# A change to a kernel

A Trainium2 kernel in raw Bass. Each change is traced through the code before it is run; then its result is given, and at the end why.

## The kernel

This version passes the check below. Parts that the changes do not touch are left out, as marked.

~~~python
import math
from contextlib import ExitStack
import concourse.bass as bass
from concourse import mybir
F32 = mybir.dt.float32
F16 = mybir.dt.float16
BF16 = mybir.dt.bfloat16
I32 = mybir.dt.int32
U32 = mybir.dt.uint32
ALU = mybir.AluOpType
ACT = mybir.ActivationFunctionType
AX_X = mybir.AxisListType.X
P = 128
HEADS, HD = 16, 8
EXPERTS, TOP = 8, 2
LN_EPS = 1e-5
NORM_EPS = 1e-6
COS_CAP = 1e8
TINY = 1e-30
W1_SCALE = 16.0
def decoder_layer(nc, x, xT, ctxT, w_qkvT, w_oT, w_xvT, b_v, w_tT, b_t, gate_w, w1, b1T, w2, b2, out):
    T = x.shape[0]
    TILES = T // P
    PAIRS = TILES // 2
    CD, XH = ctxT.shape[0], w_tT.shape[1]
    FF = w1.shape[2]
# ... lines 27 to 33 stand in the diff
    LEFT = 2
    EARLY = (TOP * 2 * P * (PAIRS - LEFT) - EXPERTS * (ET - 1) + ET - 1) // ET
# ... lines 36 to 41 stand in the diff
    x_rows = nc.dram_tensor("x_rows", (EXPERTS * CAP + DUMMIES * ET, ROW), F32, kind="Internal").ap()
    y_rows = nc.dram_tensor("y_rows", (TOP * T + PADS * P, P), F32, kind="Internal").ap()
    with ExitStack() as ctx:
        def sb(name, shape, dt=F32):
            return ctx.enter_context(nc.sbuf_tensor(name, shape, dt))
        def sem(name):
            return ctx.enter_context(nc.semaphore(name))
        wqkv = sb("wqkv", [P, 3 * P])
        wo = sb("wo", [P, P])
        wxv = sb("wxv", [P, XH])
        bv = sb("bv", [XH, 1])
        wt = sb("wt", [CD, XH])
        bt = sb("bt", [XH, 1])
        gw = sb("gw", [P, EXPERTS])
        ctx_sb = sb("ctx_sb", [CD, T])
        w1_raw = sb("w1_raw", [P, EXPERTS * FF])
        w1_hi = sb("w1_hi", [P, EXPERTS * FF], F16)
# ... lines 59 to 65 left out
        before = sb("before", [P, P], BF16)
# ... lines 67 to 73 left out
        iota_ei = sb("iota_ei", [P, EXPERTS], I32)
        base_ei = sb("base_ei", [P, EXPERTS], I32)
        iota_ji = sb("iota_ji", [P, SLOTS], I32)
        returns = sb("returns", [P, TILES, TOP], I32)
        pick = sb("pick", [TILES, TILES, P])
        padding = sb("padding", [P, PADS, ROW])
        tT = sb("tT", [XH, T])
        tsq = sb("tsq", [XH, T])
# ... lines 82 to 84 left out
        itn_row = sb("itn_row", [P, T])
# ... lines 86 to 119 left out
        share = sb("share", [P, 2, TOP])
        gsum = sb("gsum", [P, 2])
        rgsum = sb("rgsum", [P, 2])
        onehot = sb("onehot", [P, 2 * TOP, EXPERTS])
# ... lines 124 to 127 left out
        placed = sb("placed", [P, 2 * TOP, EXPERTS])
        rowi = [sb(f"rowi{p}", [P, 2 * TOP], I32) for p in range(3)]
        pay = [sb(f"pay{p}", [P, 2, TOP, ROW]) for p in range(3)]
        cnt_i = sb("cnt_i", [P, EXPERTS], I32)
        cup_i = sb("cup_i", [P, EXPERTS], I32)
        nt_i = sb("nt_i", [P, EXPERTS], I32)
# ... lines 134 to 146 left out
        row_i = sb("row_i", [P, SLOTS], I32)
        e_i = sb("e_i", [P, SLOTS], I32)
        def cut_up(buffer, width):
            flat = buffer[:, :, :].rearrange("p t c -> p (t c)")
            return [flat[:, r * 2 * width:(r + 1) * 2 * width].rearrange("p (t c) -> p t c", t=2) for r in range(RING)]
        xrow = cut_up(kv, ROW)
        y_sb = cut_up(prod, P)
        ridx = [sb(f"ridx{r}", [P, 2], I32) for r in range(RING)]
        wrow = [sb(f"wrow{r}", [P, 2]) for r in range(RING)]
        ysum = sb("ysum", [P, 2, P])
        xeT = [sb(f"xeT{r}", [P, 2 * ET], F16) for r in range(2)]
        g_sb = [sb(f"g_sb{r}", [P, FC * ET]) for r in range(2)]
        y_in = sb("y_in", [P, TOP, TILES, P])
# ... lines 160 to 166 left out
        ps = ctx.enter_context(nc.psum_tensor("ps", [P, 8, 512], F32))
        bank = [ps[:, b, :] for b in range(8)]
# ... lines 169 to 171 left out
        HB = [[bank[2 * h + f // 2][:, f % 2 * ET:(f % 2 + 1) * ET] for f in range(FC)] for h in range(2)]
        XB = [bank[4], bank[5]]
        YB = [bank[6], bank[7]]
        def early(j):
            return isinstance(j, int) and j < EARLY
        def x_bank(j, r):
            return bank[0] if early(j) else XB[r % 2]
        def y_bank(j, r):
            return bank[1] if early(j) else YB[r % 2]
        def h_bank(j, r):
            return HB[1] if early(j) else HB[(r - EARLY + 1) % 2]
        def dots_of(m):
            return TR if isinstance(m, int) and m == PAIRS - 1 else DOT
        def y_of(m):
            return bank[0] if isinstance(m, int) and m == PAIRS - 1 else MM
        ld_wqkv, ld_w, ld_ctx, ld_big, ld_w1 = sem("ld_wqkv"), sem("ld_w"), sem("ld_ctx"), sem("ld_big"), sem("ld_w1")
        ld_x = [sem(f"ld_x{p}") for p in range(2)]
        ld_xT = [sem(f"ld_xT{p}") for p in range(2)]
        consts, vconsts = sem("consts"), sem("vconsts")
        tproj, tread, tnorm, tn2_ok, itn_ok, itnT_ps, itnT_ok, itnrow_ps, itnrow_ok = (
            sem(n) for n in ("tproj", "tread", "tnorm", "tn2_ok", "itn_ok", "itnT_ps", "itnT_ok", "itnrow_ps", "itnrow_ok"))
        w1hi_ok, w1lo_ok = sem("w1hi_ok"), sem("w1lo_ok")
# ... lines 194 to 198 left out
        dot_ps, vn2_ok, ivn_ok, dot_read, x2_ok, x2T_ps, x2T_ok = (
            sem(n) for n in ("dot_ps", "vn2_ok", "ivn_ok", "dot_read", "x2_ok", "x2T_ps", "x2T_ok"))
        gate_ps, gdif_ok, gexp_ok, member_ok, macc_ok, pos_ps, pos_read, row_ok = (
            sem(n) for n in ("gate_ps", "gdif_ok", "gexp_ok", "member_ok", "macc_ok", "pos_ps", "pos_read", "row_ok"))
        apart, w_ok, msum_ok, share_ok = sem("apart"), sem("w_ok"), sem("msum_ok"), sem("share_ok")
# ... lines 204 to 207 left out
        cnt_read, table_ok, tsteps = sem("cnt_read"), sem("table_ok"), sem("tsteps")
        filled = [sem(f"filled{p}") for p in range(2)]
        spare_ok = sem("spare_ok")
        ld_row = [sem(f"ld_row{r}") for r in range(RING)]
        xe_ps, xehi_ok, xe_ok, ridx_ok, wrow_ok, h_ps, g_ok, y2_ps, y2_ok, yw_ok = (
            sem(n) for n in ("xe_ps", "xehi_ok", "xe_ok", "ridx_ok", "wrow_ok", "h_ps", "g_ok", "y2_ps", "y2_ok", "yw_ok"))
        returned = [sem(f"returned{r}") for r in range(RING)]
        GROUPS = [(0, 3), (3, 7), (7, 11), (11, 14), (14, TILES)]
        ld_y = [sem(f"ld_y{q}") for q in range(len(GROUPS))]
        assert GROUPS[-1] == (TILES - 2, TILES)
        z_ok = sem("z_ok")
        o_last = sem("o_last")
        zsteps, mv3_ok, ve3_ok, rstd3_ok, nmr3_ok, o_ok, stored = (
            sem(n) for n in ("zsteps", "mv3_ok", "ve3_ok", "rstd3_ok", "nmr3_ok", "o_ok", "stored"))
        CONSTS = 17
        VCONSTS = 5
        SPLIT_AT = {1: range(0, EXPERTS // 2), 2: range(EXPERTS // 2, EXPERTS)}
# ... lines 225 to 231 stand in the diff
            for n in range(3):
                step(n, n % 2, n // 2, True, True, n >= 1, n >= 2, False)
            with eng.Fori(1, (PAIRS - 2) // 2) as i:
                step(2 * i + 1, 1, i, True, True, True, True, True)
                step(2 * i + 2, 0, i + 1, True, True, True, True, True)
            step(PAIRS - 1, 1, PAIRS // 2 - 1, False, True, True, True, True)
        def at(n, k):
            return isinstance(n, int) and n == k
        def expert_tiles(eng, step, behind=0):
            first = -(-EARLY // RING)
            for j in range(EARLY, first * RING):
                step(j, j // RING, j % RING)
            with eng.Fori(first, SLOTS // RING) as i:
                for r in range(RING):
                    step(RING * i + r, i, r)
            for j in range(SLOTS // RING * RING, SLOTS + behind):
                step(j, j // RING, j % RING)
        def near(j, i, r, d):
            return j + d, i + (r + d) // RING, (r + d) % RING
        def there(j):
            return not isinstance(j, int) or 0 <= j < SLOTS
        def norm_events(n):
            return n if not isinstance(n, int) or n < PAIRS else n + 1
        def wait_apart(eng, *pairs):
            for s, value in pairs:
                at_least(eng, s, value)
            eng.sem_inc(apart, 1)
        def at_least(eng, s, value):
            if not isinstance(value, int) or value > 0:
                eng.wait_ge(s, value)
        def row_of(eng, j):
            return eng.value_load(row_i[0:1, bass.ds(j, 1)], min_val=0, max_val=SPARE)
        def outer_operands(p, t, d0, ds):
            k = phi[p][:, t, P:2 * P].rearrange("p (h d o) -> p d h o", d=HD, o=1)[:, d0:d0 + ds, :, :]
            v = v_sb[:, t, :].rearrange("p (o h e) -> p o h e", o=1, e=HD)
            o = kv[:, t, d0 * P:(d0 + ds) * P].rearrange("p (d h e) -> p d h e", d=ds, e=HD)
            return k.broadcast_to([P, ds, HEADS, HD]), v.broadcast_to([P, ds, HEADS, HD]), o
        def load_results(eng, k):
            for r in range(RING):
                eng.wait_ge(returned[r], 2 * 16 * len(range(r, SLOTS, RING)))
            for q, (t0, t1) in enumerate(GROUPS):
                eng.dma_start(y_in[:, k, t0:t1, :], y_dram[:, k, t0:t1, :]).then_inc(ld_y[q], 16)
        block = ctx.enter_context(nc.Block())
        @block.sync
        def _(sp):
            def load_xT(n, p):
                at_least(sp, qkv_ps, n - 1)
                sp.dma_start(xT_sb[p][:, :], xT_dram[:, n, :]).then_inc(ld_xT[p], 16)
            def load_x(n, p):
                at_least(sp, y_read, n - 1)
                sp.dma_start(x_sb[p][:, :, :], x_dram[:, n, :, :]).then_inc(ld_x[p], 16)
# ... lines 283 to 292 stand in the diff
            for dst, src in ((wo, w_oT), (wxv, w_xvT), (bv, b_v), (gw, gate_w)):
                sp.dma_start(dst[:, :], src).then_inc(ld_w, 16)
            sp.dma_start(w1_raw[:, :].rearrange("p (e f) -> p e f", e=EXPERTS),
                         w1.rearrange("e d f -> d e f")).then_inc(ld_w1, 16)
            sp.dma_start(w2_sb[:, :].rearrange("p (a d) -> p a d", d=P),
                         w2.rearrange("e (c p) d -> p (e c) d", p=P)).then_inc(ld_big, 16)
            sp.dma_start(b1_sb[:, :], b1T).then_inc(ld_big, 16)
            sp.dma_start(b2_sb[:, :], b2.rearrange("(a e) d -> a (e d)", a=1).broadcast_to([P, EXPERTS * P])).then_inc(ld_big, 16)
            def step(n, p, h, s0, s1, s2, s3, s4):
                if s0 and not at(n, 0):
# ... lines 303 to 331 stand in the diff
            expert_tiles(sp, load_row)
            load_results(sp, 0)
            for q, (t0, t1) in enumerate(GROUPS):
                sp.wait_ge(o_ok, min(t1, TILES - 1))
                if t1 == TILES:
                    sp.wait_ge(o_last, 1)
                sp.dma_start(out_dram[:, t0:t1, :], o_sb[:, t0:t1, :]).then_inc(stored, 16)
            sp.wait_ge(stored, 16 * len(GROUPS))
        @block.gpsimd
        def _(pool):
            pool.memset(ident[:, :], 0.0).then_inc(consts, 1)
            pool.memset(upto[:, :], 1.0).then_inc(consts, 1)
            pool.memset(before[:, :], 1.0).then_inc(consts, 1)
            pool.memset(ones[:, :], 1.0).then_inc(consts, 1)
            pool.memset(half[:, :], -0.5).then_inc(consts, 1)
            pool.memset(euler[:, :], math.e).then_inc(consts, 1)
            pool.wait_ge(consts, 6)
            pool.affine_select(out=ident[:, :], in_=ident[:, :], compare_op=ALU.not_equal, fill=1.0, base=0,
                               pattern=[[-1, P]], channel_multiplier=1).then_inc(consts, 1)
            pool.affine_select(out=upto[:, :], in_=upto[:, :], compare_op=ALU.is_ge, fill=0.0, base=0,
                               pattern=[[1, P]], channel_multiplier=-1).then_inc(consts, 1)
            pool.affine_select(out=before[:, :], in_=before[:, :], compare_op=ALU.is_gt, fill=0.0, base=0,
                               pattern=[[1, P]], channel_multiplier=-1).then_inc(consts, 1)
            pool.memset(pick[:, :, :], 1.0).then_inc(consts, 1)
            pool.memset(padding[:, :, :], 0.0).then_inc(consts, 1)
# ... lines 357 to 364 stand in the diff
            pool.iota(iota_ji[:, :], [[1, SLOTS]], base=0, channel_multiplier=0).then_inc(consts, 1)
            def inverse_norms():
                pool.wait_ge(tn2_ok, 1)
                pool.tensor_tensor(itn[:, :], tn2[:, :], half[:, :], ALU.pow).then_inc(itn_ok, 1)
            def rstd_of(n, first, second):
                lo, hi = 0 if first else 2, 4 if second else 2
                k = norm_events(n) if second else n
                if first:
                    pool.wait_ge(mv1_ok, 2 * n)
                if second:
                    pool.wait_ge(mv2_ok, 2 * (n - 1))
                wait_apart(pool, (nmr_ok, k - 1), (x1_ok, 2 * (n - 1)), (x2_ok, 2 * (n - 2)))
                pool.tensor_scalar(ve[:, lo:hi], mv[:, lo:hi, 1], LN_EPS, None, ALU.add).then_inc(ve_ok, 1)
                pool.wait_ge(ve_ok, k)
                pool.tensor_tensor(rstd[:, lo:hi], ve[:, lo:hi], half[:, 0:hi - lo], ALU.pow).then_inc(rstd_ok, 1)
            def ivn_of(m):
                pool.wait_ge(vn2_ok, m + 1)
                pool.tensor_tensor(ivn[:, :], vn2[:, :], half[:, 0:2], ALU.pow).then_inc(ivn_ok, 1)
            def sent_before(m, p, h):
# ... lines 384 to 390 stand in the diff
            def exp_of(m):
                pool.wait_ge(gdif_ok, m + 1)
                at_least(pool, w_ok, m)
                pool.tensor_tensor(share[:, :, 1], euler[:, :], gdif[:, :], ALU.pow).then_inc(gexp_ok, 1)
            pool.wait_ge(consts, CONSTS)
            pool.dma_start(y_rows[TOP * T:TOP * T + P, :], ident[:, :]).then_inc(scattered[1], 16)
            pool.sem_inc(sent, 1)
            def step(n, p, h, s0, s1, s2, s3, s4):
                if at(n, 1):
                    inverse_norms()
                if s3:
                    ivn_of(n - 2)
                if s2:
                    rstd_of(n, s2, s3)
                if s4:
                    sent_before(n - 3, 1 - p, h - 2 + p)
                    scatter(n - 3, 1 - p, h - 2 + p, 1 - p)
            pipeline(pool, step)
            L = PAIRS - 1
            rstd_of(PAIRS, True, False)
            ivn_of(L - 1)
# ... lines 412 to 419 stand in the diff
            exp_of(L)
            scatter(L - 1, 0, L // 2, 0, [1])
            scatter(L, 1, L // 2, 2)
            def give_back(j, i, r):
                wait_apart(pool, (yw_ok, 2 * (j + 1)), (ridx_ok, j + 1))
                for t in range(2):
                    pool.indirect_dma_start(y_rows, bass.IndirectOffsetOnAxis(ap=ridx[r][:, t:t + 1], axis=0),
                                            y_sb[r][:, t, :], None).then_inc(returned[r], 16)
            for j in range(EARLY):
                give_back(j, j // RING, j % RING)
            expert_tiles(pool, give_back)
            for q, (t0, t1) in enumerate(GROUPS):
                pool.wait_ge(mv3_ok, t1)
                pool.tensor_scalar(ve3[:, t0:t1], mv3[:, t0:t1, 1], TOP * TOP * LN_EPS, None, ALU.add).then_inc(ve3_ok, 1)
                pool.wait_ge(ve3_ok, q + 1)
                pool.tensor_tensor(rstd3[:, t0:t1], ve3[:, t0:t1], half[:, 0:t1 - t0], ALU.pow).then_inc(rstd3_ok, 1)
        @block.tensor
        def _(pe):
            def ctx_project():
                pe.wait_ge(ld_ctx, 16 * CTX_LOADS)
                for c in range(T // 512):
                    pe.matmul(bank[4 + c][0:XH, :], wt[:, :], ctx_sb[:, c * 512:(c + 1) * 512],
                              start=True, stop=True).then_inc(tproj, 1)
            def ctx_norms():
                pe.wait_ge(tread, 2 * (T // 512))
# ... lines 445 to 447 left out
            def ctx_turn():
                pe.wait_ge(itn_ok, 1)
                pe.wait_ge(consts, CONSTS)
                pe.transpose(DOT[0:TILES, 0:P], itn[:, :], ident[:, :]).then_inc(itnT_ps, 1)
            def ctx_row(c):
                pe.wait_ge(itnT_ok, 1)
                at_least(pe, itnrow_ok, c - 1)
# ... lines 455 to 458 left out
            def project(n, p, h):
                if at(n, 0):
                    pe.wait_ge(ld_wqkv, 16)
                pe.wait_ge(ld_xT[p], 16 * (h + 1))
                at_least(pe, qkv_read, 3 * n)
                at_least(pe, kcum_read, n)
# ... lines 465 to 467 left out
            def cum_k(n, p):
                if at(n, 0):
                    pe.wait_ge(consts, 9)
# ... lines 471 to 475 left out
            def cum_kv(n, u):
                pe.wait_ge(kv_ok, 2 * n + u // 2 + 1)
                at_least(pe, prod_ok, 4 * n + u - 1)
                pe.matmul(CUM[u % 2][:, :], upto[:, :], kv[:, u // 2, (u % 2) * 512:(u % 2 + 1) * 512],
                          start=True, stop=True).then_inc(cum_ps, 1)
            def attend(m, t):
                pe.wait_ge(prod_ok, 4 * m + 2 * t + 2)
                at_least(pe, oT_ok, m)
# ... lines 484 to 487 left out
            def out_proj(m):
                pe.wait_ge(oT_ok, m + 1)
                if not at(m, PAIRS - 1):
                    at_least(pe, vT_ok, 2 * m)
# ... lines 492 to 494 left out
            def turn_x1(m, p):
                pe.wait_ge(x1_ok, 2 * (m + 1))
                if not at(m, PAIRS - 1):
                    at_least(pe, dot_read, m)
# ... lines 499 to 501 left out
            def cross_v(m, turned):
                pe.wait_ge(x1T_ok, m + 1)
                pe.wait_ge(y_read, min(m + 1, PAIRS - 1) if isinstance(m, int) else m + 1)
                if turned:
                    at_least(pe, x2T_ok, m)
                pe.matmul(MM[0:XH, 0:2 * P], wxv[:, :], x1T[:, :], start=True, stop=True).then_inc(vT_ps, 1)
            def cross_dots(m):
                pe.wait_ge(vT_ok, 2 * (m + 1))
                for t in range(2):
                    pe.matmul(dots_of(m)[:, 2 * P + t:2 * P + t + 1], vsq[:, t * P:(t + 1) * P], ones[0:XH, 0:1], start=True, stop=True)
                    last = pe.matmul(dots_of(m)[:, t * P:(t + 1) * P], vT[:, t * P:(t + 1) * P],
                                     tT[:, bass.ds(2 * P * m + t * P, P)], start=True, stop=True)
                last.then_inc(dot_ps, 1)
            def turn_x2(m, q):
                pe.wait_ge(x2_ok, 2 * (m + 1))
                pe.wait_ge(vT_ok, 2 * PAIRS if at(m, PAIRS - 2) or at(m, PAIRS - 1) else 2 * (m + 1))
                pe.wait_ge(y_read, min(m + 2, PAIRS - 1) if isinstance(m, int) else m + 2)
# ... lines 519 to 521 left out
            def gate(m):
                pe.wait_ge(x2T_ok, m + 1)
                pe.wait_ge(pos_read, m + 1)
                if at(m, PAIRS - LEFT):
                    pe.wait_ge(cnt_read, 1)
                for t in range(2):
                    last = pe.matmul(GATE[:, t * EXPERTS:(t + 1) * EXPERTS], x2T[:, t * P:(t + 1) * P], gw[:, :],
                                     start=True, stop=True)
                last.then_inc(gate_ps, 1)
            def positions(m, p):
                pe.wait_ge(member_ok, m + 1)
                pe.wait_ge(macc_ok, m + 1)
                for t in range(2):
                    o = GATE[:, (2 + t) * EXPERTS:(3 + t) * EXPERTS]
                    pe.matmul(o, before[:, :], member[p][:, t, :], start=True, stop=False)
                    if t == 1:
                        pe.matmul(o, ones16[:, :], member[p][:, 0, :], start=False, stop=False)
                    last = pe.matmul(o, ones16[:, :], macc[p][:, :], start=False, stop=True)
                if at(m, PAIRS - LEFT - 1) or at(m, PAIRS - 1):
                    pe.wait_ge(macc_ok, m + 2)
                    last = pe.matmul(GATE[:, 4 * EXPERTS:5 * EXPERTS], ones16[:, :], macc[1 - p][:, :], start=True, stop=True)
                last.then_inc(pos_ps, 1)
            def step(n, p, h, s0, s1, s2, s3, s4):
                if at(n, 1):
                    pe.wait_ge(ld_w, 16 * W_LOADS)
                if at(n, 2):
# ... lines 548 to 560 left out
                if s4:
                    gate(n - 3)
                if at(n, 1):
# ... lines 564 to 568 left out
                if at(n, 1):
# ... lines 570 to 572 left out
                if at(n, 1):
# ... lines 574 to 576 left out
                if at(n, 0):
# ... lines 578 to 580 left out
                if s4:
                    positions(n - 3, 1 - p)
                if at(n, 1):
# ... lines 584 to 586 left out
                if at(n, 1):
# ... lines 588 to 590 left out
            project(0, 0, 0)
            ctx_project()
            pipeline(pe, step)
            L = PAIRS - 1
            attend(L, 0)
            attend(L, 1)
            turn_x2(L - 2, 1)
            turn_x1(L - 1, 0)
            out_proj(L)
            gate(L - 2)
            cross_v(L - 1, True)
            cross_dots(L - 1)
            positions(L - 2, 1)
            turn_x1(L, 1)
            cross_v(L, False)
            cross_dots(L)
            turn_x2(L - 1, 0)
# ... lines 608 to 619 stand in the diff
                    pe.wait_ge(y_read, PAIRS)
                elif at(j, EARLY):
                    pe.wait_ge(dot_read, PAIRS)
                    pe.wait_ge(x2T_ok, PAIRS)
                else:
                    at_least(pe, xe_ok, j if early(j) else j - 1)
                for t in range(2):
                    last = pe.transpose(x_bank(j, r)[:, t * P:(t + 1) * P], xrow[r][:, t, 0:P], ident[:, :])
                last.then_inc(xe_ps, 1)
            def expert_of(j):
                return pe.value_load(e_i[0:1, bass.ds(j, 1)], min_val=0, max_val=EXPERTS - 1)
            def layer1(j, i, r, e):
                pe.wait_ge(xe_ok, j + 1)
                at_least(pe, g_ok, FC * (j if early(j) or at(j, EARLY) else j - 1))
                if at(j, EARLY + 1):
                    pe.wait_ge(y2_ok, EARLY)
                for f in range(FC):
                    o = h_bank(j, r)[f]
                    hi = w1_hi[:, bass.ds(e * FF + f * P, P)]
                    pe.matmul(o, hi, xeT[r % 2][:, 0:ET], start=True, stop=False)
                    pe.matmul(o, hi, xeT[r % 2][:, ET:2 * ET], start=False, stop=False)
                    last = pe.matmul(o, w1_lo[:, bass.ds(e * FF + f * P, P)], xeT[r % 2][:, 0:ET], start=False, stop=True)
                last.then_inc(h_ps, 1)
            def layer2(j, i, r, e):
                pe.wait_ge(g_ok, FC * (j + 1))
                if at(j, 0):
                    pe.wait_ge(kcum_read, PAIRS)
                if at(j, EARLY):
                    pe.wait_ge(cnt_read, 2)
                    pe.wait_ge(pos_read, PAIRS + 1)
                at_least(pe, y2_ok, j if early(j) else j - 1)
                for t in range(2):
                    for f in range(FC):
                        g = g_sb[r % 2][:, f * ET + t * P:f * ET + (t + 1) * P]
                        last = pe.matmul(y_bank(j, r)[:, t * P:(t + 1) * P], g, w2_sb[:, bass.ds(e * FF + f * P, P)],
                                         start=(f == 0), stop=(f == FC - 1))
                last.then_inc(y2_ps, 1)
            experts = [None] * RING
            def expert_tile(j, i, r):
                if there(j + 1):
                    turn_rows(*near(j, i, r, 1))
                if there(j):
                    experts[r] = expert_of(j)
                    layer1(j, i, r, experts[r])
# ... lines 664 to 676 stand in the diff
                if j:
                    layer2(j - 1, (j - 1) // RING, (j - 1) % RING, experts[(j - 1) % RING])
            expert_tiles(pe, expert_tile, behind=1)
        @block.scalar
        def _(act):
            act.dma_start(wqkv[:, :], w_qkvT).then_inc(ld_wqkv, 16)
            act.preload_act_table(ACT.Exp)
            act.dma_start(ctx_sb[:, :], ctxT).then_inc(ld_ctx, 16)
            act.dma_start(wt[:, :], w_tT).then_inc(ld_ctx, 16)
            act.dma_start(bt[:, :], b_t).then_inc(ld_ctx, 16)
            def ctx_out():
                act.wait_ge(ld_ctx, 16 * CTX_LOADS)
                for c in range(T // 512):
                    act.wait_ge(tproj, c + 1)
                    cols = slice(c * 512, (c + 1) * 512)
                    act.activation(tT[:, cols], bank[4 + c][0:XH, :], ACT.Identity, bias=bt[:, :]).then_inc(tread, 1)
                    act.activation(tsq[:, cols], bank[4 + c][0:XH, :], ACT.Square, bias=bt[:, :]).then_inc(tread, 1)
# ... lines 694 to 699 left out
            def qkv_out(n):
                act.wait_ge(qkv_ps, n + 1)
                at_least(act, phi_ok, n)
                act.activation(e_qk[:, :, :], QKV[:, :, 0:2 * P], ACT.Exp).then_inc(qkv_read, 1)
                act.activation(r_qk[:, :, :], QKV[:, :, 0:2 * P], ACT.Relu).then_inc(qkv_read, 1)
                at_least(act, kv_ok, 2 * n)
                act.activation(v_sb[:, :, :], QKV[:, :, 2 * P:3 * P], ACT.Copy).then_inc(qkv_read, 1)
            def oT_out(m):
                act.wait_ge(oT_ps, 2 * (m + 1))
                at_least(act, y_ps, m)
                act.activation(oT[:, :], TR[:, 0:2 * P], ACT.Copy).then_inc(oT_ok, 1)
            def norm1(m, p):
                act.wait_ge(nmr_ok, m + 1)
                act.wait_ge(rstd_ok, m + 1)
                at_least(act, r2_ok, m - 1)
# ... lines 715 to 717 left out
            def x1T_out(m):
                act.wait_ge(x1T_ps, m + 1)
                at_least(act, vT_ps, m)
                act.activation(x1T[:, :], dots_of(m)[:, 0:2 * P], ACT.Copy).then_inc(x1T_ok, 1)
            def v_out(m):
                act.wait_ge(vT_ps, m + 1)
                at_least(act, dot_ps, m)
                act.activation(vT[:, :], MM[0:XH, 0:2 * P], ACT.Identity, bias=bv[:, :]).then_inc(vT_ok, 1)
                act.activation(vsq[:, :], MM[0:XH, 0:2 * P], ACT.Square, bias=bv[:, :]).then_inc(vT_ok, 1)
            def norm2(m, p, q):
                k = m + 2 if not isinstance(m, int) or m < PAIRS - 2 else m + 3
# ... lines 729 to 732 left out
                for t in range(2):
                    act.activation(pay[q][:, t, :, 0:P],
                                   r2[p][:, t, :].rearrange("p (a c) -> p a c", a=1).broadcast_to([P, TOP, P]),
                                   ACT.Identity, bias=nmr[:, 2 + t:3 + t], scale=rstd[:, 2 + t:3 + t]).then_inc(x2_ok, 1)
# ... lines 737 to 739 left out
            def gate_exp(m):
                act.wait_ge(gdif_ok, m + 1)
                at_least(act, w_ok, m)
                act.activation(share[:, :, 1], gdif[:, :], ACT.Exp).then_inc(gexp_ok, 1)
            def cosine_scale(m):
                act.wait_ge(ivn_ok, m + 1)
                for t in range(2):
                    act.activation(wcos[:, t, :], itn_row[:, bass.ds(2 * P * m + t * P, P)], ACT.Copy,
                                   scale=ivn[:, t:t + 1]).then_inc(wcos_ok, 1)
            def high_w1(e):
                if at(e, 0):
                    act.wait_ge(ld_w1, 16)
                cols = slice(e * FF, (e + 1) * FF)
                act.activation(w1_hi[:, cols], w1_raw[:, cols], ACT.Copy, scale=W1_SCALE).then_inc(w1hi_ok, 1)
            def step(n, p, h, s0, s1, s2, s3, s4):
# ... lines 755 to 761 left out
                if isinstance(n, int) and n in SPLIT_AT:
# ... lines 763 to 766 left out
                if at(n, 1):
# ... lines 768 to 771 left out
                if at(n, 1):
# ... lines 773 to 775 left out
                if at(n, 1):
# ... lines 777 to 785 left out
            L = PAIRS - 1
# ... lines 787 to 801 left out
            act.wait_ge(table_ok, 2)
            act.wait_ge(ld_big, 16 * BIG_LOADS)
            def take_high(j, i, r):
                act.wait_ge(xe_ps, j + 1)
                at_least(act, h_ps, j - 1)
                act.activation(xeT[r % 2][:, 0:ET], x_bank(j, r)[:, 0:ET], ACT.Copy).then_inc(xehi_ok, 1)
            def gelu(j, i, r):
                e = act.value_load(e_i[0:1, bass.ds(j, 1)], min_val=0, max_val=EXPERTS - 1)
                act.wait_ge(h_ps, j + 1)
                at_least(act, y2_ps, j - 1)
                for f in range(FC):
                    act.activation(g_sb[r % 2][:, f * ET:(f + 1) * ET], h_bank(j, r)[f], ACT.Gelu,
                                   bias=b1_sb[:, bass.ds(e * FC + f, 1)], scale=1.0 / W1_SCALE).then_inc(g_ok, 1)
            def expert_tile(j, i, r):
                if there(j + 1):
                    take_high(*near(j, i, r, 1))
                gelu(j, i, r)
            take_high(0, 0, 0)
            for j in range(EARLY):
                if j + 1 < EARLY:
                    take_high(j + 1, (j + 1) // RING, (j + 1) % RING)
                gelu(j, j // RING, j % RING)
            act.wait_ge(table_ok, 4)
            take_high(EARLY, EARLY // RING, EARLY % RING)
# ... lines 826 to 834 left out
        def _(dve):
# ... lines 836 to 838 left out
            dve.memset(ones16[:, :], 1.0).then_inc(vconsts, 1)
# ... lines 840 to 844 left out
            def more_constants():
                dve.wait_ge(consts, CONSTS)
                dve.tensor_copy(ident16[:, :], ident[:, :]).then_inc(vconsts, 1)
                dve.tensor_copy(iota_e[:, :], iota_ei[:, :]).then_inc(vconsts, 1)
                dve.tensor_copy(base_e[:, :], base_ei[:, :]).then_inc(vconsts, 1)
                dve.tensor_scalar(iota_j[:, :], iota_ji[:, :], float(ET), None, ALU.mult).then_inc(vconsts, 1)
                dve.wait_ge(vconsts, VCONSTS)
# ... lines 852 to 882 left out
            def weigh(n, u):
# ... lines 884 to 887 left out
                if half_u == 0 and not at(n, 0):
# ... lines 889 to 893 left out
            def residual1(m, p, h):
                dve.wait_ge(y_ps, m + 1)
                dve.wait_ge(ld_x[p], 16 * (h + 1))
                at_least(dve, x1_ok, 2 * m)
# ... lines 898 to 906 left out
            def shifts(n, first, second):
                lo, hi = 0 if first else 2, 4 if second else 2
                dve.wait_ge(rstd_ok, norm_events(n) if second else n)
                if first:
# ... lines 911 to 915 left out
            def split_w1(e):
                cols = slice(e * FF, (e + 1) * FF)
                dve.wait_ge(w1hi_ok, e + 1)
                dve.scalar_tensor_tensor(out=w1_lo[:, cols], in0=w1_raw[:, cols], scalar=W1_SCALE, in1=w1_hi[:, cols],
                                         op0=ALU.mult, op1=ALU.subtract).then_inc(w1lo_ok, 1)
# ... lines 921 to 928 left out
            def residual2(m, p):
                dve.wait_ge(dot_read, m + 1)
                dve.wait_ge(x1_ok, 2 * (m + 1))
                at_least(dve, x2_ok, 2 * (m - 1))
# ... lines 933 to 951 left out
            def gate_onehot(m):
                dve.wait_ge(gate_in, G * m + 4)
                dve.tensor_tensor(
                    onehot[:, :, :].rearrange("p (t k) e -> p t k e", k=TOP),
                    iota_e[:, :].rearrange("p (a b e) -> p a b e", a=1, b=1).broadcast_to([P, 2, TOP, EXPERTS]),
                    idx8[:, :, 0:TOP].rearrange("p t (k o) -> p t k o", o=1).broadcast_to([P, 2, TOP, EXPERTS]),
# ... lines 958 to 964 left out
            def gate_members(m, p):
                dve.wait_ge(gate_in, G * m + 5)
                hot = onehot[:, :, :].rearrange("p (t k) e -> p t k e", k=TOP)
                dve.tensor_tensor(member[p][:, :, :], hot[:, :, 0, :], hot[:, :, 1, :], ALU.add).then_inc(member_ok, 1)
            def gate_weights(m, q):
                dve.wait_ge(gate_in, G * m + 7)
                dve.scalar_tensor_tensor(out=pay[q][:, :, :, WEIGHT], in0=share[:, :, :], scalar=float(TOP),
                                         in1=rgsum[:, :].rearrange("p (t o) -> p t o", o=1).broadcast_to([P, 2, TOP]),
                                         op0=ALU.mult, op1=ALU.mult).then_inc(w_ok, 1)
# ... lines 974 to 979 left out
            def return_rows(m, q):
                if q < 2:
                    dve.wait_ge(sent, m + 1)
                dve.tensor_copy(pay[q][:, :, :, RETURN].bitcast(I32), returns[:, bass.ds(2 * m, 2), :]).then_inc(returns_ok, 1)
# ... lines 984 to 988 left out
            def row_pick(m):
                dve.wait_ge(pos_read, m + 2)
                dve.tensor_tensor(
                    placed[:, :, :].rearrange("p (t k) e -> p t k e", k=TOP),
                    onehot[:, :, :].rearrange("p (t k) e -> p t k e", k=TOP),
                    place[:, :, :].rearrange("p t (o e) -> p t o e", o=1).broadcast_to([P, 2, TOP, EXPERTS]),
                    ALU.mult).then_inc(row_in, 1)
            def row_index(m, q):
                dve.wait_ge(row_in, m + 1)
                with nc.allow_low_precision(reason="row numbers are whole and below 2**24"):
                    dve.tensor_reduce(rowi[q][:, :], placed[:, :, :], AX_X, ALU.add).then_inc(row_ok, 1)
            def step(n, p, h, s0, s1, s2, s3, s4):
                m2, m3, m4 = n - 1, n - 2, n - 3
                if at(n, 1):
# ... lines 1003 to 1020 left out
                if at(n, 0):
# ... lines 1022 to 1032 left out
                if isinstance(n, int) and n in SPLIT_AT:
# ... lines 1034 to 1063 left out
            def count_out():
                dve.tensor_copy(cnt_i[:, :], GATE[:, 4 * EXPERTS:5 * EXPERTS]).then_inc(cnt_read, 1)
            def plan(k, j0, j1, last):
# ... lines 1067 to 1070 left out
                if last:
                    blocks = cup_i
                    link(tsteps, s + 1, dve.tensor_scalar(cup_i[:, :], cnt_i[:, :], float(ET - 1), None, ALU.add))
                else:
                    dve.sem_inc(tsteps, 1)
                link(tsteps, s + 2, dve.tensor_scalar(nt_i[:, :], blocks[:, :], ET.bit_length() - 1, None, ALU.logical_shift_right))
                link(tsteps, s + 3, dve.tensor_scalar(full[:, :], nt_i[:, :], float(ET), None, ALU.mult))
# ... lines 1078 to 1082 left out
                link(tsteps, s + 7, dve.scalar_tensor_tensor(out=jump[:, :], in0=used[:, 1:EXPERTS + 1], scalar=float(CAP), in1=full[:, :],
# ... lines 1084 to 1091 left out
                dve.tensor_scalar(row_i[:, j0:j1], row_j[:, 0:n], float(SPARE), None, ALU.min).then_inc(table_ok, 1)
                dve.tensor_scalar(e_i[:, j0:j1], ej[:, 0:n], float(EXPERTS - 1), None, ALU.min).then_inc(table_ok, 1)
# ... lines 1094 to 1096 left out
                link(tsteps, s + 13, dve.tensor_scalar(room[:, :], lower[:, :], -1.0, float(ET * n), ALU.mult, ALU.add))
# ... lines 1098 to 1101 left out
            def gate_choice(m, p):
                gate_top(m)
                gate_gap(m)
                gate_index(m)
                gate_onehot(m)
                gate_members(m, p)
                members_sum(m, p)
                members_count(m, p)
            def gate_share(m, q):
                gate_sum(m)
                gate_inverse(m)
                gate_weights(m, q)
            def rows(m, q):
                row_base(m)
                row_pick(m)
                row_index(m, q)
# ... lines 1118 to 1123 left out
            L = PAIRS - 1
            residual1(L, 1, L // 2)
            stats1(L, 0)
            stats1(L, 1)
            moments1(PAIRS)
            return_rows(L - 2, 1)
            gate_choice(L - 2, 1)
            cross_norm(L - 1)
            gate_share(L - 2, 1)
            shifts(PAIRS, True, False)
            rows(L - 2, 1)
            count_out()
            cross(PAIRS, L - 1, 0)
            cross_norm(L)
            shifts(PAIRS, False, True)
            plan(0, 0, EARLY, False)
            cross(PAIRS + 1, L, 1)
            return_rows(L - 1, 0)
            gate_choice(L - 1, 0)
            shifts(PAIRS + 1, False, True)
# ... lines 1144 to 1154 stand in the diff
                                  ALU.subtract).then_inc(xe_ok, 1)
            def take_returns(j, i, r):
                dve.wait_ge(ld_row[r], 16 * (i + 1))
                at_least(dve, returned[r], 2 * 16 * i)
                dve.tensor_copy(ridx[r][:, :], xrow[r][:, :, RETURN].bitcast(I32)).then_inc(ridx_ok, 1)
                dve.tensor_copy(wrow[r][:, :], xrow[r][:, :, WEIGHT]).then_inc(wrow_ok, 1)
            def give(j, i, r):
                if at(j, 0):
                    dve.wait_ge(oT_ps, 2 * PAIRS)
                e = dve.value_load(e_i[0:1, bass.ds(j, 1)], min_val=0, max_val=EXPERTS - 1)
                dve.wait_ge(y2_ps, j + 1)
                at_least(dve, yw_ok, 2 * j)
                dve.tensor_tensor(ysum[:, :, :], y_bank(j, r)[:, 0:2 * P].rearrange("p (t d) -> p t d", t=2),
                                  b2_sb[:, bass.ds(e * P, P)].rearrange("p (o d) -> p o d", o=1).broadcast_to([P, 2, P]),
                                  ALU.add).then_inc(y2_ok, 1)
                dve.wait_ge(y2_ok, j + 1)
                dve.wait_ge(wrow_ok, j + 1)
                for t in range(2):
                    dve.scalar_tensor_tensor(out=y_sb[r][:, t, :], in0=ysum[:, t, :], scalar=wrow[r][:, t:t + 1],
                                             in1=xrow[r][:, t, 0:P], op0=ALU.mult, op1=ALU.add).then_inc(yw_ok, 1)
            def expert_tile(j, i, r):
                if there(j + 1):
                    take(*near(j, i, r, 1))
                if there(j - 1):
                    give(*near(j, i, r, -1))
# ... lines 1180 to 1194 stand in the diff
            def shift3(q):
                t0, t1 = GROUPS[q]
                dve.wait_ge(rstd3_ok, q + 1)
                dve.scalar_tensor_tensor(out=nmr3[:, t0:t1], in0=mv3[:, t0:t1, 0], scalar=-1.0, in1=rstd3[:, t0:t1],
                                         op0=ALU.mult, op1=ALU.mult).then_inc(nmr3_ok, 1)
            for q, (t0, t1) in enumerate(GROUPS):
                dve.wait_ge(ld_y[q], 16 * TOP)
                dve.tensor_tensor(z[:, t0:t1, :], y_in[:, 0, t0:t1, :], y_in[:, 1, t0:t1, :], ALU.add).then_inc(z_ok, 1)
                dve.wait_ge(z_ok, q + 1)
                for t in range(t0, t1):
                    dve.bn_stats(st3[:, t, :], z[:, t, :]).then_inc(zsteps, 1)
                if q:
                    shift3(q - 1)
                for t in range(t0, t1):
                    dve.wait_ge(zsteps, t + 1)
                    dve.bn_aggr(mv3[:, t, :], st3[:, t, :]).then_inc(mv3_ok, 1)
# ... lines 1211 to 1213 left out
def kernel(x, ctx_768, L0_attn_Wq, L0_attn_Wk, L0_attn_Wv, L0_attn_Wo, L0_xattn_Wv, L0_xattn_bv, L0_xattn_Wt, L0_xattn_bt,
# ... lines 1215 to 1221 left out
    def columns(a):
        return np.ascontiguousarray(np.asarray(a).T)
    batch, seq, hidden = np.shape(x)
    experts, ff = np.shape(L0_ffn_b1)
    arrays = {
# ... lines 1227 to 1229 left out
        "w_qkvT": np.ascontiguousarray(np.concatenate([np.asarray(w) for w in (L0_attn_Wq, L0_attn_Wk, L0_attn_Wv)]).T),
# ... lines 1231 to 1248 left out
~~~

## The check

Each version is built for the chip and then run in the instruction-level simulator with its race detector on. The run must end, and the outputs must be finite and agree with the reference within bounds. A version can fail by a data race, a semaphore race, a deadlock, NaN or inf, wrong values, a read of memory that it has not written, or a refusal by the build. The simulator fills memory that was never written with NaN and refuses most reads of bytes that still belong to an earlier tile.

## Change 1, to the kernel above

~~~diff
--- before.py
+++ after.py
@@ -27,7 +27,7 @@
     FC = FF // P
     ET = 2 * P
     SLOTS = TOP * T // ET + EXPERTS - 1
-    RING = 4
+    RING = 6
     assert RING % 2 == 0 and PAIRS % 2 == 0
     CAP = T + ET
     CHUNKS = CAP // ET
@@ -36,6 +36,7 @@
     DUMMIES = EXPERTS - 1
     SPARE = EXPERTS * CAP + (DUMMIES - 1) * ET
     PADS = EXPERTS * ET // P
+    assert CHUNKS == PAIRS + 1
     RETURN, WEIGHT = P, P + 1
     ROW = P + 2
     SCAN = HEADS * HD * HD
@@ -225,7 +226,7 @@
         W_LOADS, CTX_LOADS, BIG_LOADS = 4, 3, 3
         xT_dram = xT.rearrange("d (n c) -> d n c", c=2 * P)
         x_dram = x.rearrange("(n t p) d -> p n t d", t=2, p=P)
-        fill_dram = x_rows[0:EXPERTS * CAP, :].rearrange("(e k t p) c -> p k e t c", e=EXPERTS, t=2, p=P)
+        fill_dram = x_rows[0:EXPERTS * CAP, :].rearrange("(e k p t) c -> p k e (t c)", e=EXPERTS, t=2, p=P)
         out_dram = out.rearrange("(p t) d -> p t d", p=P)
         y_dram = y_rows[0:TOP * T, :].rearrange("(k p t) d -> p k t d", k=TOP, p=P)
         def pipeline(eng, step):
@@ -283,10 +284,9 @@
             def fill(n, p, h):
                 if at(n, 0):
                     sp.wait_ge(consts, CONSTS)
-                at_least(sp, filled[p], 2 * 16 * h)
-                for t in range(2):
-                    sp.dma_start(fill_dram[:, n, :, t, :],
-                                 padding[:, :, :].rearrange("p (e t) c -> p e t c", t=2)[:, :, t, :]).then_inc(filled[p], 16)
+                at_least(sp, filled[p], 16 * h)
+                sp.dma_start(fill_dram[:, n, :, :],
+                             padding[:, :, :].rearrange("p (e t) c -> p e (t c)", t=2)).then_inc(filled[p], 16)
             load_xT(0, 0)
             load_xT(1, 1)
             load_x(0, 0)
@@ -303,29 +303,33 @@
                     load_xT(n + 1, 1 - p)
                 if s1 and not at(n, 0):
                     load_x(n, p)
-                fill(n, p, h)
+                if at(n, 1) or at(n, 2):
+                    fill(2 * n - 1, 1, n - 1)
+                    fill(2 * n, 0, n)
+                elif at(n, PAIRS - 1):
+                    sp.dma_start(x_rows[EXPERTS * CAP:, :].rearrange("(r p t) c -> p r (t c)", p=P, t=2),
+                                 padding[:, 0:2 * DUMMIES, :].rearrange("p (r t) c -> p r (t c)", t=2)).then_inc(spare_ok, 16)
+                elif at(n, 0):
+                    fill(0, 0, 0)
+                else:
+                    fill(n + 2, p, h + 1)
             pipeline(sp, step)
-            for k in range(PAIRS, CHUNKS):
-                fill(k, k % 2, k // 2)
-            sp.dma_start(x_rows[EXPERTS * CAP:, :].rearrange("(r p) c -> p r c", p=P),
-                         padding[:, 0:DUMMIES * ET // P, :]).then_inc(spare_ok, 16)
             sp.wait_ge(table_ok, 2)
-            first_rows = [row_of(sp, j) for j in range(RING)]
+            first_rows = [row_of(sp, j) for j in range(EARLY)]
             sp.wait_ge(cum_ps, 4 * PAIRS)
             for p in range(2):
                 sp.wait_ge(scattered[p], 16 * (p + 2 * TOP * ((PAIRS - LEFT) // 2)))
             def load_row(j, i, r):
                 wait_apart(sp, (xe_ps, j - RING + 1))
                 at_least(sp, yw_ok, 2 * (j - RING + 1))
-                row = first_rows[j] if isinstance(j, int) and j < RING else row_of(sp, j)
-                sp.dma_start(xrow[r], x_rows[bass.ds(row, ET), :].rearrange("(t p) c -> p t c", p=P)).then_inc(ld_row[r], 16)
-            for j in range(RING):
-                load_row(j, 0, j)
-            for j in range(RING, EARLY):
+                row = first_rows[j] if early(j) else row_of(sp, j)
+                sp.dma_start(xrow[r].rearrange("p t c -> p (t c)"),
+                             x_rows[bass.ds(row, ET), :].rearrange("(p t) c -> p (t c)", p=P)).then_inc(ld_row[r], 16)
+            for j in range(EARLY):
                 load_row(j, j // RING, j % RING)
             sp.wait_ge(table_ok, 4)
             for p in range(2):
-                sp.wait_ge(filled[p], 2 * 16 * len(range(p, CHUNKS, 2)))
+                sp.wait_ge(filled[p], 16 * len(range(p, CHUNKS, 2)))
             sp.wait_ge(spare_ok, 16)
             sp.wait_ge(scattered[0], 16 * 2 * TOP * (PAIRS // 2))
             sp.wait_ge(scattered[2], 16 * 2 * TOP)
@@ -357,8 +361,8 @@
             pool.wait_ge(consts, 11)
             pool.affine_select(out=pick[:, :, :], in_=pick[:, :, :], compare_op=ALU.is_equal, fill=0.0, base=0,
                                pattern=[[1, TILES], [0, P]], channel_multiplier=-1).then_inc(consts, 1)
-            pool.iota(padding[:, :, RETURN:RETURN + 1].bitcast(I32), [[P, PADS]], base=TOP * T,
-                      channel_multiplier=1).then_inc(consts, 1)
+            pool.iota(padding[:, :, :].rearrange("p (e t) c -> p e t c", t=2)[:, :, :, RETURN].bitcast(I32),
+                      [[ET, EXPERTS], [1, 2]], base=TOP * T, channel_multiplier=2).then_inc(consts, 1)
             pool.iota(returns[:, :, :], [[P, TILES], [T, TOP]], base=0, channel_multiplier=1).then_inc(consts, 1)
             pool.iota(iota_ei[:, :], [[1, EXPERTS]], base=0, channel_multiplier=0).then_inc(consts, 1)
             pool.iota(base_ei[:, :], [[CAP, EXPERTS]], base=0, channel_multiplier=0).then_inc(consts, 1)
@@ -384,7 +388,7 @@
                 pool.wait_ge(scattered[1 - p], 16 * (2 * TOP * (h + p) + 1 - p))
                 pool.sem_inc(sent, 1)
             def scatter(m, p, h, q, tiles=(0, 1)):
-                wait_apart(pool, (row_ok, m + 1), (returns_ok, m + 1), (w_ok, m + 1), (x2_ok, 2 * (m + 1)), (filled[p], 2 * 16 * (h + 1)))
+                wait_apart(pool, (row_ok, m + 1), (returns_ok, m + 1), (w_ok, m + 1), (x2_ok, 2 * (m + 1)), (filled[p], 16 * (h + 1)))
                 for c in range(TOP * tiles[0], TOP * (tiles[-1] + 1)):
                     pool.indirect_dma_start(x_rows, bass.IndirectOffsetOnAxis(ap=rowi[q][:, c:c + 1], axis=0),
                                             pay[q][:, c // TOP, c % TOP, :], None).then_inc(scattered[q], 16)
@@ -412,8 +416,8 @@
             sent_before(L - 2, 1, L // 2 - 1)
             scatter(L - 2, 1, L // 2 - 1, 1, [0])
             rstd_of(PAIRS, False, True)
+            scatter(L - 2, 1, L // 2 - 1, 1, [1])
             ivn_of(L)
-            scatter(L - 2, 1, L // 2 - 1, 1, [1])
             rstd_of(PAIRS + 1, False, True)
             exp_of(L - 1)
             scatter(L - 1, 0, L // 2, 0, [0])
@@ -608,12 +612,6 @@
             gate(L - 1)
             positions(L - 1, 0)
             turn_x2(L, 2)
-            gate(L)
-            pe.wait_ge(vconsts, VCONSTS)
-            pe.wait_ge(w1hi_ok, EXPERTS)
-            pe.wait_ge(w1lo_ok, EXPERTS)
-            pe.wait_ge(ld_big, 16 * BIG_LOADS)
-            pe.wait_ge(table_ok, 2)
             def turn_rows(j, i, r):
                 pe.wait_ge(ld_row[r], 16 * (i + 1))
                 if at(j, 0):
@@ -664,13 +662,20 @@
                 if there(j - 1):
                     layer2(*near(j, i, r, -1), experts[r - 1] if r else expert_of(j - 1))
             turn_rows(0, 0, 0)
-            positions(L, 1)
+            gate(L)
+            pe.wait_ge(vconsts, VCONSTS)
+            pe.wait_ge(w1hi_ok, EXPERTS)
+            pe.wait_ge(w1lo_ok, EXPERTS)
+            pe.wait_ge(ld_big, 16 * BIG_LOADS)
+            pe.wait_ge(table_ok, 2)
             for j in range(EARLY):
                 r = j % RING
                 if j + 1 < EARLY:
                     turn_rows(j + 1, (j + 1) // RING, (j + 1) % RING)
                 experts[r] = expert_of(j)
                 layer1(j, j // RING, r, experts[r])
+                if j == 0:
+                    positions(L, 1)
                 if j + 1 == EARLY:
                     pe.wait_ge(table_ok, 4)
                     turn_rows(EARLY, EARLY // RING, EARLY % RING)
@@ -1144,11 +1149,6 @@
             gate_share(L - 1, 0)
             rows(L - 1, 0)
             return_rows(L, 2)
-            gate_choice(L, 1)
-            gate_share(L, 2)
-            rows(L, 2)
-            count_out()
-            dve.wait_ge(ld_big, 16 * BIG_LOADS)
             def take(j, i, r):
                 dve.wait_ge(xehi_ok, j + 1)
                 dve.tensor_tensor(xeT[r % 2][:, ET:2 * ET], x_bank(j, r)[:, 0:ET], xeT[r % 2][:, 0:ET],
@@ -1180,15 +1180,21 @@
                 if there(j):
                     take_returns(j, i, r)
             dve.wait_ge(table_ok, 2)
+            dve.wait_ge(ld_big, 16 * BIG_LOADS)
             take(0, 0, 0)
+            gate_choice(L, 1)
+            gate_share(L, 2)
+            take(1, 0, 1)
+            rows(L, 2)
+            count_out()
+            take_returns(0, 0, 0)
             plan(1, EARLY, SLOTS, True)
             dve.wait_ge(table_ok, 4)
-            for j in range(EARLY):
+            for j in range(1, EARLY):
                 i, r = j // RING, j % RING
                 if j + 1 < EARLY:
                     take(*near(j, i, r, 1))
-                if j:
-                    give(*near(j, i, r, -1))
+                give(*near(j, i, r, -1))
                 take_returns(j, i, r)
             take(EARLY, EARLY // RING, EARLY % RING)
             expert_tiles(dve, expert_tile, behind=1)
~~~

### Trace

1. Hunks in order:
   - RING goes from 4 to 6. This touches the `xrow`, `y_sb`, `ridx` and `wrow` slots, the `ld_row` and `returned` semaphores, and every Fori split.
   - A `CHUNKS` assert is added. `fill_dram`, `fill`, the spare fill and the row loads are regrouped as `(p t)`, and `filled` now counts 16 per chunk.
   - `first_rows` covers EARLY rows. The padding iota is re-patterned. The scatter wait becomes `16 * (h + 1)`.
   - `ivn_of(L)` moves behind a scatter.
   - On PE, `gate(L)` and five waits move behind `turn_rows(0)`, and `positions(L, 1)` moves behind `layer1(0)`.
   - On DVE, the last gate work moves between `take(0)`, `take(1)` and `plan(1)`.

2. Constants. `GROUPS[-1] == (TILES - 2, TILES)` with start 14 gives TILES=16, T=2048, PAIRS=8. ET=256, so SLOTS=16+7=23, CAP=2304 and CHUNKS=9=PAIRS+1. EARLY=(3072-2040+255)//256=1287//256=5.

3. Do six slots fit? `xrow` needs 6\*2\*130=1560 columns per partition. `kv` is indexed as `[t, d0*P...]` over 1024 for each of two t, so it has 2048. `y_sb` needs 6\*256=1536; the declaration of `prod` is left out. Growth of `ridx` and `wrow` is a few bytes. No conflict shows.

4. Fill. n=0 fills chunk 0; n=1 fills 1 and 2; n=2 fills 3 and 4. The Fori trips n=3..6 call `fill(n + 2, p, h + 1)`: n=3 gives (5,1,2) and n=6 gives (8,0,4). n=7 fills the spare. Each chunk appears once, and the waits `16 * h` match. Scatter m reaches per-expert positions below 256(m+1), hence chunks 0..m. It waits for its own parity, and earlier scatters on the same queue waited for the other. At the end `16 * len(range(p, CHUNKS, 2))` is 80 and 64, which agrees with five and four fills.

5. Shapes and padding. Fill source and destination are both [128, 8, 260]. The spare has r=7 and 14 padding columns. The iota gives 4096+256e+t+2p, which is 2048 distinct rows inside `PADS*P`=2048. Partition p of a row load now holds rows 2p and 2p+1, and each row carries its own RETURN and WEIGHT, so the permutation follows the data.

6. Could the new order deadlock? `turn_rows(0)` needs `ld_row[0]`, which needs `table_ok` 2, `cum_ps` and the first six pairs' scatters. DVE runs `plan(0)` before any work on L's gate. Then DVE `take(0)` needs ACT's `take_high(0)`; `gate_choice(L)` needs `gate(L)`, placed directly after `turn_rows(0)`; `take(1)` needs `turn_rows(1)`, which waits only for `xe_ok` 1. `positions(L)` comes after `layer1(0)`, also needing `xe_ok` 1. `rows(L)` follows `take(1)`. No cycle appears in the printed lines.

7. Loop splitting with RING=6. `first = -(-5 // 6)`=1, so the integer prefix is `range(5, 6)`, only j=5. The Fori runs i=1,2, covering j=6..17, and the tail is 18..22 (23 with `behind`). With RING=4, `first` was 2 and the prefix was 5, 6, 7. So j=6 used to be a Python integer and is now a loop expression. Which `at(...)` tests depended on that?

8. First test: in `layer2`, `if at(j, EARLY)` waits for `cnt_read` 2 and `pos_read` PAIRS+1. Tile 5's layer2 is issued from step 6, now with expression j-1, so `at` is False and both waits vanish. Are they implied? The same PE step first runs `layer1(6)`, which waits `xe_ok` 7. DVE issues `rows(L, 2)` and `count_out()` before its later takes, and its queue is strict FIFO by the Trainium skill's PSUM page. The wait on `take(6)` therefore comes after those reads of GATE. This loss is covered.

9. Second test: in `layer1`, `if at(j, EARLY + 1): pe.wait_ge(y2_ok, EARLY)`. EARLY+1=6, and the only call for tile 6 is in the Fori with i=1, r=0. `at(n, k)` requires an int, so the wait is not emitted at all.

10. What did it guard? `h_bank(6, 0)` is `HB[(0 - 5 + 1) % 2]`=`HB[0]`: f=0,1 in bank 0 and f=2,3 in bank 1. The value of FF is in inputs not printed; the two banks reserved per h and this wait point to FC=4. Early tiles use `bank[1]` as `y_bank`, so `layer2(4)` writes bank 1 and DVE's `give(4)` reads it, incrementing `y2_ok` to 5.

11. Is `give(4)` ordered before `layer1(6)` by anything else? PE sequence: step 5 is `turn_rows(6)`, `layer1(5)`, `layer2(4)`; step 6 is `turn_rows(7)`, `layer1(6)`, `layer2(5)`.
    - `layer2(4)` waits `y2_ok` 4, which covers only `give(3)`.
    - `turn_rows(7)` waits `ld_row[1]` 32 and `xe_ok` 6. The load of row 7 needed `xe_ps` 2 and `yw_ok` 4, i.e. `give(1)`.
    - `layer1(6)` waits `xe_ok` 7 and `g_ok` FC\*5. The latter comes from ACT's `gelu(4)`, which waits `h_ps` and `y2_ps`, not DVE's give.
    - `xe_ok` 7 comes from `take(6)`. DVE's step 5 reads `take(*near(j, i, r, 1))` and then `give(*near(j, i, r, -1))`, so `take(6)` precedes `give(4)`.

    Nothing reaches `y2_ok` 5.

12. Consequence: PE may write bank 1, all partitions, with `start=True` while DVE's `ysum` add for tile 4 still reads it. The Trainium skill's PSUM page makes a TensorE write against a VectorE read in one bank and quadrant a collision, and guarding is by bank. The write could also overwrite tile 4's sum, but the missing order alone is enough for a detector.

13. Remaining bank choices: x and h parity survive because RING is even, and `y_bank(5)` is `YB[1]` in both the PE and DVE calls. `load_results` counts `range(r, 23, 6)`, matching the six slots. `ivn_of(L)` moving past a scatter breaks no printed wait.

14. The dropped `y2_ok` wait is the strongest finding. It is structural, present in every build with RING=6 and EARLY=5, and leaves bank 1 unordered between `layer1(6)` and `give(4)`. Wrong values would be possible only on some schedules and would come after the report. The residual doubt is FC=4. The forecast is a data race on PSUM bank 1.

Verdict before the run: it fails with a data race (chance of passing: 6 in 100).

### Result

The version failed with a data race.

~~~text
PsumBankConflict: PSUM bank conflict (core 0): DVE READ(ps) and the earlier PE WRITE(ps) both use PSUM bank 1, partitions 0-31, and nothing orders them: the earlier instruction is PE instruction #515 and engine DVE is only synchronized with PE instructions through #501.
Prior Instruction I-2151 :  PE Matmult out=[dt.float32@ps_set+768:[[4096, 128], [1, 256]]] in=[dt.float16@xeT0_set:[[512, 128], [1, 256]], dt.float16@w1_lo_set:R[PE_tmp_2149][[4096, 128], [1, 128]]] start_tensor_calc=False stop_tensor_calc=True tile_size=(128, 128) tile_position=(0, 0)  update:S[h_ps]++1
Current Instruction I-5105 : DVE TensorTensor out=[dt.float32@ysum_set:[[256, 128], [1, 256]]] in=[dt.float32@ps_set+512:[[4096, 128], [1, 256]], dt.float32@b2_sb_set:R[DVE_tmp_5110][[1024, 128], [0, 2], [1, 128]]] op=AluOpType.add  update:S[y2_ok]++1
~~~

## Trying a fix

Steps 9 to 12 found it. PE #515 is the last `layer1(6)` matmul of f=3, writing `ps_set+768`; I-5105 is `give(4)` reading `ps_set+512`. Both lie in bank 1. `expert_tiles` must keep tiles through EARLY + 1 as Python integers, which restores this `y2_ok` wait and step 8's lost pair alike.

~~~diff
--- before.py
+++ after.py
@@ -240,5 +240,5 @@
             return isinstance(n, int) and n == k
         def expert_tiles(eng, step, behind=0):
-            first = -(-EARLY // RING)
+            first = -(-(EARLY + 2) // RING)
             for j in range(EARLY, first * RING):
                 step(j, j // RING, j % RING)
~~~

`first` becomes 2: tiles 5 to 11 are unrolled, the Fori covers 12 to 17, and the tail stays. `layer1(6)` then waits for `y2_ok` 5. That wait cannot deadlock: `layer2(4)` was issued one step earlier, and `give(4)` needs nothing from `layer1(6)`. Slots and banks are unchanged. Remaining risks are the single-trip loop, longer code, and a later fault hidden by this one, such as returns to shared padding rows with six slots in flight. Chance of passing: 77 in 100.

The patched version passed the check.

The pass confirms this cure for the check's inputs; the patched version was not run on a chip. It adds little order beyond the lost wait: step 8's restored pair was already implied. It gives up one Fori trip, now unrolled, and no hunk of the change. "must keep" is too strong: `at_least(pe, y2_ok, j - 1)` in `layer1` for later tiles would also order tile 6. No run tested each hunk alone.

## Why change 1 failed

The deciding rule is one bank and quadrant for one engine at a time, from the Trainium skill's PSUM page and the message. With RING=4 the prefix 5, 6, 7 kept tile 6 an integer, and so kept its `y2_ok` wait. By that page a chip is harmed when the accesses overlap: error 1004 and wrong data. An early f=2 write would also overwrite the sum (not run).

The trace in hindsight. The forecast was right. Step 9 decided it, with step 11 showing that no other wait covers `give(4)`. Step 6 is false in saying `turn_rows(1)` "waits only for `xe_ok` 1": the code also has `pe.wait_ge(ld_row[r], 16 * (i + 1))`, here `ld_row[1]` at 16. That load does not depend on the moved gate work, so the step's conclusion stands. Step 1 is false in saying that RING touches "every Fori split": it sets those of `expert_tiles`, while the Fori in `pipeline` goes by `PAIRS`. Step 10 inferred FC=4 without the inputs; the message shows that f=3 exists, since `HB[0]` reaches the reported write address there. Step 3 left the declaration of `prod` open, and no result prints its size; the patched version passing with the same RING answers it for the check.

To carry over. When a ring size or unroll bound changes, recompute which tile numbers remain Python integers, and check that each wait guarded by `at(j, constant)` is still emitted for its tile, or that other waits give the same order, as they do for step 8's pair.
